# A change to a kernel

A Trainium2 kernel in raw Bass. Each change is traced through the code before it is run; then its result is given, and at the end why.

## The inputs

From the reference program:

~~~python
kernel_name = 'mk_metaformer_d1_conv_nhwc1024_r4_0f139f'
~~~

The reference program's inputs, by name, type and shape:

~~~text
x: float32 [8, 16, 16, 256]
L0_conv_Wq: float32 [256, 256]
L0_conv_bq: float32 [256]
L0_conv_Wk: float32 [256, 256]
L0_conv_bk: float32 [256]
L0_conv_Wv: float32 [256, 256]
L0_conv_bv: float32 [256]
L0_conv_Wo: float32 [256, 256]
L0_conv_bo: float32 [256]
L0_conv_sigma: float32 [1]
L0_ffn_wg: float32 [256, 8]
L0_ffn_w1: float32 [8, 256, 1024]
L0_ffn_w2: float32 [8, 1024, 256]
~~~

## The kernel

This version passes the check below. Parts that the changes do not touch are left out, as marked.

~~~python
import numpy as np
from contextlib import ExitStack
import concourse.bass as bass
from concourse import mybir
B, HH, WW, D = 8, 16, 16, 256
TB = HH * WW
N = B * TB
P = 128
DC = D // P
NT = N // P
E, F = 8, 1024
CAP = N // E
FC = F // P
EPS_C, EPS_T = 1e-6, 1e-5
COL_TOK, COL_GATE, COL_NMR, COL_RSTD = D, D + 1, D + 2, D + 3
RW = D + 4
NOWHERE = 2 * N
OFF = -1e30
# ... lines 19 to 43 stand in the diff
def wait(eng, sem, value):
    if isinstance(value, int) and value <= 0:
        return
    eng.wait_ge(sem, value)
class Chain:
    def __init__(self, eng, sem, start, steps):
        self.eng, self.sem, self.start, self.steps, self.n = eng, sem, start, steps, 0
    def mark(self, instruction):
        instruction.then_inc(self.sem, 1)
        self.n += 1
    def done(self, instruction=None):
        if instruction is not None:
            self.mark(instruction)
# ... lines 57 to 64 stand in the diff
        def sb(name, shape, dt=f32):
            return ctx.enter_context(nc.sbuf_tensor(name, shape, dt))
        def bank(name):
# ... lines 68 to 84 stand in the diff
        wg_sb = sb("wg_sb", [P, DC, E])
        sigma_sb = sb("sigma_sb", [P, 1])
        decay = sb("decay", [P, 2])
        mask_row, mask_col = sb("mask_row", [P, P]), sb("mask_col", [P, 2 * TB])
        a_sb = sb("a_sb", [P, DC, D])
        woT = sb("woT", [P, DC, D])
        mT = sb("mT", [P, DC, D])
# ... lines 92 to 98 stand in the diff
        xn = sb("xn", [P, 2, D])
        xb = [sb(f"xb{j}", [P, 2, D]) for j in range(2)]
        xT = [sb(f"xT{j}", [P, DC, TB]) for j in range(2)]
        qT = [sb(f"qT{j}", [P, DC, TB]) for j in range(2)]
        v_sb = sb("v_sb", [P, 2, D])
# ... lines 104 to 109 left out
        row = [sb(f"row{j}", [P, 2, RW]) for j in range(2)]
# ... lines 111 to 114 left out
        lmax, shifted, lexp = sb("lmax", [P, 2]), sb("shifted", [P, 2, E]), sb("lexp", [P, 2, E])
        ranked, rmax = sb("ranked", [P, 2, E]), sb("rmax", [P, 2])
        chosen = sb("chosen", [P, 2, E], bf16)
        both = sb("both", [P, E], bf16)
        before = [sb(f"before{j}", [P, E], bf16) for j in range(2)]
        gsum = sb("gsum", [P, 2])
# ... lines 121 to 132 stand in the diff
        def halves(j):
            return banks[j][:, :].rearrange("p (a b) -> p a b", a=2)
# ... lines 135 to 147 stand in the diff
        y_sent = [sem(f"y_sent{j}") for j in range(2)]
        slots_empty, empty_ready = sem("slots_empty"), sem("empty_ready")
        tables = sem("tables")
        setup_step = sem("setup_step")
        fold_a, fold_wo, fold_m, fold_b = sem("fold_a"), sem("fold_wo"), sem("fold_m"), sem("fold_b")
        a_ready, wo_ready, m_ready, b_ready = sem("a_ready"), sem("wo_ready"), sem("m_ready"), sem("b_ready")
        var_ready, rstd_ready, nmr_ready = sem("var_ready"), sem("rstd_ready"), sem("nmr_ready")
        xn_ready, xb_ready = sem("xn_ready"), sem("xb_ready")
        xT_made, xT_ready = sem("xT_made"), sem("xT_ready")
# ... lines 157 to 161 left out
        o_made, x2_ready = sem("o_made"), sem("x2_ready")
        var2_ready, rstd2_ready, xn2_ready = sem("var2_ready"), sem("rstd2_ready"), sem("xn2_ready")
        x2T_made, x2T_ready = sem("x2T_made"), sem("x2T_ready")
        logit_made, shifted_ready, lexp_ready = sem("logit_made"), sem("shifted_ready"), sem("lexp_ready")
# ... lines 166 to 174 stand in the diff
        block = ctx.enter_context(nc.Block())
        x_view = x.rearrange("b h w d -> (b h w) d").rearrange("(t p) d -> p t d", p=P)
        out_rows = out.rearrange("b h w d -> (b h w) d")
        out_view = out_rows.rearrange("(t p) d -> p t d", p=P)
        slots_view = slots.rearrange("(t p) r -> p t r", p=P)
        w1_view = w1.rearrange("e (c p) f -> e p c f", p=P)
        w2_view = w2.rearrange("e (c p) d -> e p c d", p=P)
        def matrix(w):
            return w.rearrange("(c p) d -> p c d", p=P)
        def pairs(eng, first, last, body):
            assert (last - first) % 2 == 1
            with eng.Fori(0, (last - first + 1) // 2) as turn:
                for step in range(2):
                    n = first + step
                    body(turn + n // 2, n % 2)
        def peeled(n, body, **how):
# ... lines 191 to 224 stand in the diff
            pool.wait_ge(token_ready, 1)
            nc.gpsimd.memset(empty[:, COL_TOK:COL_TOK + 1].bitcast(i32), NOWHERE).then_inc(empty_ready, 1)
            for g, (a, b) in enumerate(((0, 4), (4, NT))):
# ... lines 228 to 234 stand in the diff
                    nc.gpsimd.indirect_dma_start(
                        slots, bass.IndirectOffsetOnAxis(ap=slot[j][:, t:t + 1].bitcast(u32), axis=0),
# ... lines 237 to 253 stand in the diff
            for j in range(2):
                pool.wait_ge(x2_stored[j], 16 * (B // 2))
            def scatter_y(k, j):
                wait_apart(pool, y_ready[j], k + 1, pool_passed)
                for c in range(2):
# ... lines 259 to 265 stand in the diff
            for d in range(DC):
# ... lines 267 to 279 stand in the diff
            step.then_inc(fold_b, 1)
            def transpose_x(k, j):
                i = 2 * k + j
                pe.wait_ge(xn_ready, i + 1)
                wait(pe, xT_ready, i)
# ... lines 285 to 287 left out
                step.then_inc(xT_made, 1)
            def query(k, j):
                i = 2 * k + j
                pe.wait_ge(xT_ready, i + 1)
                wait(pe, q_ready, 2 * i)
# ... lines 293 to 296 left out
            def batch(k, j, before_it=True, next_one=True):
# ... lines 298 to 300 left out
                wait(pe, top_ready, i)
# ... lines 302 to 305 left out
                wait(pe, v_ready, i)
# ... lines 307 to 317 left out
                wait(pe, pT_ready, i)
# ... lines 319 to 322 left out
                if before_it:
                    logits(i - 1)
                pe.wait_ge(pT_ready, i + 1)
                pe.wait_ge(v_ready, i + 1)
                wait(pe, x2_ready, i)
# ... lines 328 to 346 stand in the diff
                step.then_inc(logit_made, 1)
            def counts(i, j):
                pe.wait_ge(chosen_ready, i + 1)
                nc.tensor.matmul(ps_count[:, 0, :], upper[:, :], chosen[:, 0, :], start=True, stop=False)
                nc.tensor.matmul(ps_count[:, 0, :], ones[:, :], before[j][:, :], start=False, stop=True)
                nc.tensor.matmul(ps_count[:, 1, :], upper[:, :], chosen[:, 1, :], start=True, stop=False)
                nc.tensor.matmul(ps_count[:, 1, :], ones[:, :], chosen[:, 0, :], start=False, stop=False)
                nc.tensor.matmul(ps_count[:, 1, :], ones[:, :], before[j][:, :], start=False, stop=True).then_inc(count_made, 1)
            peeled(0, transpose_x)
            pe.wait_ge(wo_ready, 1)
            for d in range(DC):
# ... lines 358 to 363 stand in the diff
            pe.wait_ge(a_ready, 1)
# ... lines 365 to 370 stand in the diff
            transpose_x2(B - 1)
            logits(B - 1)
            counts(B - 1, (B - 1) % 2)
# ... lines 374 to 403 stand in the diff
                if two_on:
                    gather_T(k + 1, j)
                expert_out(k, j)
            peeled(0, gather_T)
            peeled(1, gather_T)
# ... lines 409 to 427 stand in the diff
            nc.scalar.activation(woT[:, :, :], ps_s, ACT.Copy).then_inc(wo_ready, 1)
# ... lines 429 to 434 stand in the diff
                for d in range(DC):
# ... lines 436 to 441 stand in the diff
                    nc.scalar.activation(e_row[:, t, :], s_row[:, t, :], ACT.Exp, bias=ntop[:, 2 + t:3 + t], accum_out=esum[:, 2 + t:3 + t]).then_inc(e_ready, 1)
                if before_it:
                    transposed_x2(i - 1)
                act.wait_ge(v_made, i + 1)
                wait(act, o_made, i)
                nc.scalar.activation(v_sb[:, :, :], ps_v, ACT.Copy).then_inc(v_ready, 1)
# ... lines 448 to 450 left out
                nc.scalar.activation(pT[:, :, :], ps_pT, ACT.Copy).then_inc(pT_ready, 1)
                if before_it:
# ... lines 453 to 483 stand in the diff
            pairs(act, 0, E - 3, expert)
            peeled(E - 2, expert, two_on=False)
        @block.vector
        def _(dve):
            setup = Chain(dve, setup_step, 0, None)
# ... lines 489 to 492 left out
            def first_norm(a, b):
                for i in range(a, b):
                    if i % 4 == 0:
                        dve.wait_ge(x_in[i // 4], 16)
                    setup.mark(nc.vector.bn_stats(stats[:, i, :], x_sb[:, i, :]))
                setup.done()
                for i in range(a, b):
                    setup.mark(nc.vector.bn_aggr(mean_var[:, i, :], stats[:, i, :]))
                setup.done()
                nc.vector.tensor_scalar(var_eps[:, a:b], mean_var[:, a:b, 1], EPS_C, None, ALU.add).then_inc(var_ready, 1)
            def first_norm_offsets(g, a, b):
# ... lines 504 to 538 stand in the diff
            first_norm(4, NT)
            first_norm_offsets(1, 4, NT)
            dve.wait_ge(nmr_ready, 2)
            def maxima(k, j):
                i = 2 * k + j
                chain = Chain(dve, attn_step, 8 * i, 5)
# ... lines 545 to 553 left out
                nc.vector.tensor_scalar(ntop[:, :], top[:, :], -1.0, None, ALU.mult).then_inc(top_ready, 1)
            def probabilities(k, j):
                i = 2 * k + j
                chain = Chain(dve, attn_step, 8 * i + 4, 3)
                dve.wait_ge(e_ready, 4 * i + 4)
                chain.done(nc.vector.reciprocal(einv[:, :], esum[:, :]))
                wait(dve, pT_made, i)
# ... lines 561 to 563 left out
                own = [prob[:, t, t * P:(t + 1) * P] for t in range(2)]
                nc.vector.scalar_tensor_tensor(own[0], e_row[:, 0, :], einv[:, 2:3], own[0], ALU.mult, ALU.add).then_inc(attn_step, 1)
                nc.vector.scalar_tensor_tensor(own[1], e_row[:, 1, :], einv[:, 3:4], own[1], ALU.mult, ALU.add).then_inc(prob_ready, 1)
            def residual(k, j):
                i = 2 * k + j
# ... lines 569 to 576 stand in the diff
                    chain.mark(nc.vector.bn_stats(stats2[:, t, :], row[j][:, t, 0:D]))
                chain.done()
                dve.sem_inc(dve_passed, 1)
                for t in range(2):
                    chain.mark(nc.vector.bn_aggr(mean_var2[:, t, :], stats2[:, t, :]))
                chain.done()
                nc.vector.tensor_scalar(var_eps2[:, :], mean_var2[:, :, 1], EPS_T, None, ALU.add).then_inc(var2_ready, 1)
            def normalised(k, j):
                i = 2 * k + j
# ... lines 586 to 592 stand in the diff
                step.then_inc(xn2_ready, 1)
            def wide(a):
# ... lines 595 to 613 stand in the diff
                chain = Chain(dve, place_step, 6 * i, 6)
                dve.wait_ge(lexp_ready, i + 1)
                chain.mark(nc.vector.tensor_reduce(gsum[:, :], lexp[:, :, :], axis=AX.X, op=ALU.add))
                dve.wait_ge(count_made, i + 1)
# ... lines 618 to 621 left out
                chain.done(nc.vector.scalar_tensor_tensor(place[:, :], rmax[:, :], -float(CAP), loc[:, :], ALU.mult, ALU.add))
                nc.vector.scalar_tensor_tensor(slot[j][:, :], place[:, :], float(CAP * E - 1), over[:, :], ALU.add, ALU.add).then_inc(slot_ready, 1)
                chain.close()
            def batch(k, j, before_it=True, next_one=True):
# ... lines 626 to 633 stand in the diff
                if next_one:
                    transposed_x(*((k, 1) if j == 0 else (k + 1, 0)))
                probabilities(k, j)
# ... lines 637 to 651 stand in the diff
                                                   sl[:, bass.ds(r, 1), COL_NMR:COL_NMR + 1], ALU.mult, ALU.add)
# ... lines 653 to 659 stand in the diff
                    r = 4 * k + 2 * j + t
# ... lines 661 to 675 stand in the diff
    import concourse.bacc as bacc
# ... lines 677 to 684 stand in the diff
    slots = nc.dram_tensor("slots", [N, RW], mybir.dt.float32, kind="Internal").ap()
    out = nc.dram_tensor("out_0", [B, HH, WW, D], mybir.dt.float32, kind="ExternalOutput").ap()
    build(nc, *args, slots, out)
    r = run_bass_kernel_spmd(nc, [arrays], core_ids=[0])
    return r.results[0]["out_0"]
~~~

## The check

Each version is built for the chip and then run in the instruction-level simulator with its race detector on. The run must end, and the outputs must be finite and agree with the reference within bounds. A version can fail by a data race, a semaphore race, a deadlock, NaN or inf, wrong values, a read of memory that it has not written, or a refusal by the build. The simulator fills memory that was never written with NaN and refuses most reads of bytes that still belong to an earlier tile.

## Change 1, to the kernel above

~~~diff
--- before.py
+++ after.py
@@ -19,25 +19,18 @@
 def shape_constants():
     p = np.arange(P)
     k = np.arange(P)
+    kk = np.arange(TB)
     same_row = (p[:, None] // WW) == (k[None, :] // WW)
-    dist_row = np.where(same_row, (p[:, None] % WW - k[None, :] % WW) ** 2, 0).astype(np.float32)
-    off_row = np.where(same_row, 0.0, OFF).astype(np.float32)
-    kk = np.arange(TB)
-    dist_col, off_col = [], []
-    for t in range(TB // P):
-        q = t * P + p
-        same_col = (q[:, None] % WW) == (kk[None, :] % WW)
-        dist_col.append(np.where(same_col, (q[:, None] // WW - kk[None, :] // WW) ** 2, 0))
-        off_col.append(np.where(same_col, 0.0, OFF))
-    dist_col = np.concatenate(dist_col, 1).astype(np.float32)
-    off_col = np.concatenate(off_col, 1).astype(np.float32)
+    dist_row = np.where(same_row, (p[:, None] % WW - k[None, :] % WW) ** 2, 0)
+    same_col = (p[:, None] % WW) == (kk[None, :] % WW)
+    dist_col = [np.where(same_col, ((t * P + p[:, None]) // WW - kk[None, :] // WW) ** 2, 0) for t in range(TB // P)]
+    upper = k[:, None] <= k[None, :]
+    rank = np.tile(E - np.arange(E), (P, 2))
+    table = np.concatenate([upper, dist_row, ~same_row, *dist_col, ~same_col, rank], 1).astype(np.float16)
     ident = np.eye(P, dtype=np.float32)
-    upper = (k[:, None] <= k[None, :]).astype(np.float32)
-    rank = np.tile(E - np.arange(E), (P, 2)).astype(np.float32)
-    f = np.concatenate([ident, upper, dist_row, off_row, dist_col, off_col, rank], 1)
     token = (np.arange(NT)[None, :] * P + p[:, None]).astype(np.int32)
-    return np.ascontiguousarray(f), np.ascontiguousarray(token)
-CONST_W = 4 * P + 4 * TB + 2 * E
+    return np.ascontiguousarray(table), ident, np.ascontiguousarray(token)
+TABLE_W = 3 * P + 3 * TB + 2 * E
 def wait_apart(eng, sem, value, passed):
     wait(eng, sem, value)
     eng.sem_inc(passed, 1)
@@ -57,8 +50,8 @@
         self.eng.wait_ge(self.sem, self.start + self.n)
     def close(self):
         assert self.n == self.steps, (self.n, self.steps)
-def build(nc, x, Wq, bq, Wk, bk, Wv, bv, Wo, bo, sigma, wg, w1, w2, consts, tokens, slots, out):
-    f32, bf16, i32, u32 = mybir.dt.float32, mybir.dt.bfloat16, mybir.dt.int32, mybir.dt.uint32
+def build(nc, x, Wq, bq, Wk, bk, Wv, bv, Wo, bo, sigma, wg, w1, w2, tables_in, eye, tokens, slots, out):
+    f32, f32r, f16, bf16, i32, u32 = mybir.dt.float32, mybir.dt.float32r, mybir.dt.float16, mybir.dt.bfloat16, mybir.dt.int32, mybir.dt.uint32
     ALU, ACT, AX = mybir.AluOpType, mybir.ActivationFunctionType, mybir.AxisListType
     ctx = ExitStack()
     with ctx:
@@ -68,17 +61,17 @@
             return ctx.enter_context(nc.psum_tensor(name, [P, 512], f32))
         def sem(name):
             return ctx.enter_context(nc.semaphore(name))
-        const = sb("const", [P, CONST_W])
-        ident = const[:, 0:P]
-        upper_f = const[:, P:2 * P]
-        dist_row, off_row = const[:, 2 * P:3 * P], const[:, 3 * P:4 * P]
-        c0 = 4 * P
-        dist_col, off_col = const[:, c0:c0 + 2 * TB], const[:, c0 + 2 * TB:c0 + 4 * TB]
-        rank = const[:, c0 + 4 * TB:c0 + 4 * TB + 2 * E]
+        table = sb("table", [P, TABLE_W], f16)
+        upper_in, dist_row, far_row = (table[:, n * P:(n + 1) * P] for n in range(3))
+        dist_col, far_col = table[:, 3 * P:3 * P + 2 * TB], table[:, 3 * P + 2 * TB:3 * P + 3 * TB]
+        rank = table[:, 3 * P + 3 * TB:TABLE_W].rearrange("p (a b) -> p a b", a=2)
+        ident_sb = sb("ident", [P, P])
+        ident = ident_sb[:, :]
         token = sb("token", [P, NT], i32)
         upper = sb("upper", [P, P], bf16)
         ones = sb("ones", [P, P], bf16)
-        wq_sb, wk_sb, wv_sb, wo_sb = (sb(n, [P, DC, D]) for n in ("wq_sb", "wk_sb", "wv_sb", "wo_sb"))
+        w1_in_sb, w2_in_sb = sb("w1_in_sb", [P, DC, F]), sb("w2_in_sb", [P, FC, D])
+        wq_sb, wk_sb, wv_sb, wo_sb = (w2_in_sb[:, DC * n:DC * (n + 1), :] for n in range(4))
         bq_sb, bv_sb = sb("bq_sb", [P, DC]), sb("bv_sb", [P, DC])
         bv_wide = sb("bv_wide", [P, DC, P])
         bo_sb = sb("bo_sb", [P, D])
@@ -92,7 +85,9 @@
         qbias = sb("qbias", [P, DC])
         obias = sb("obias", [P, D])
         minus_half = sb("minus_half", [P, NT])
-        x_sb = sb("x_sb", [P, NT, D])
+        sl_sb = sb("sl", [P, NT * RW])
+        sl = sl_sb[:, :].rearrange("p (t r) -> p t r", t=NT)
+        x_sb = sl_sb[:, 0:NT * D].rearrange("p (t d) -> p t d", t=NT)
         stats = sb("stats", [P, NT, 6])
         mean_var = sb("mean_var", [P, NT, 2])
         var_eps, rstd, nmr = sb("var_eps", [P, NT]), sb("rstd", [P, NT]), sb("nmr", [P, NT])
@@ -121,12 +116,11 @@
         counted, loc, over, place = sb("counted", [P, 2, E]), sb("loc", [P, 2]), sb("over", [P, 2]), sb("place", [P, 2])
         slot = [sb(f"slot{j}", [P, 2], i32) for j in range(2)]
         empty = sb("empty", [P, RW])
-        sl = sb("sl", [P, NT, RW])
         xs = [sb(f"xs{j}", [P, 2, D]) for j in range(2)]
-        xgT = [sb(f"xgT{j}", [P, DC, CAP]) for j in range(2)]
-        w1_sb = [sb(f"w1_sb{j}", [P, DC, F]) for j in range(2)]
-        w2_sb = [sb(f"w2_sb{j}", [P, FC, D]) for j in range(2)]
-        hT = [sb(f"hT{j}", [P, FC, CAP]) for j in range(2)]
+        xg_high, xg_low = ([sb(f"xg_{n}{j}", [P, DC, CAP], f32r) for j in range(2)] for n in ("high", "low"))
+        w1_high, w1_low = ([sb(f"w1_{n}{j}", [P, DC, F], f32r) for j in range(2)] for n in ("high", "low"))
+        w2_high, w2_low = ([sb(f"w2_{n}{j}", [P, FC, D], f32r) for j in range(2)] for n in ("high", "low"))
+        h_high, h_low = ([sb(f"h_{n}{j}", [P, FC, CAP], f32r) for j in range(2)] for n in ("high", "low"))
         y = [sb(f"y{j}", [P, 2, D]) for j in range(2)]
         goal = [sb(f"goal{j}", [P, 2], i32) for j in range(2)]
         banks = [bank(f"bank{j}") for j in range(8)]
@@ -135,13 +129,14 @@
         ps_xT, ps_q, ps_s, ps_v, ps_pT, ps_o, ps_x2T = (halves(j) for j in range(7))
         ps_logit = banks[7][:, 0:2 * E].rearrange("p (a b) -> p a b", a=2)
         ps_count = banks[7][:, 2 * E:4 * E].rearrange("p (a b) -> p a b", a=2)
-        ps_h = [halves(0), halves(1)]
+        ps_h = [halves(n) for n in range(FC // 2)]
         ps_gT = halves(6)
         ps_y = [halves(4), halves(5)]
-        const_in, weights_in, small_in = sem("const_in"), sem("weights_in"), sem("small_in")
+        const_in, eye_in, weights_in, small_in = sem("const_in"), sem("eye_in"), sem("weights_in"), sem("small_in")
         x_in = [sem(f"x_in{j}") for j in range(4)]
-        w1_in = [sem(f"w1_in{j}") for j in range(2)]
-        w2_in = [sem(f"w2_in{j}") for j in range(2)]
+        w1_in, w2_in = sem("w1_in"), sem("w2_in")
+        w1_high_ready, w1_split, w2_high_ready, w2_split = (sem(n) for n in ("w1_high_ready", "w1_split", "w2_high_ready", "w2_split"))
+        row_free, y_free = sem("row_free"), sem("y_free")
         slots_in = [sem(f"slots_in{j}") for j in range(2)]
         x2_stored = [sem(f"x2_stored{j}") for j in range(2)]
         row_sent = [sem(f"row_sent{j}") for j in range(2)]
@@ -166,9 +161,9 @@
         chosen_ready, count_made, slot_ready = sem("chosen_ready"), sem("count_made"), sem("slot_ready")
         token_ready = sem("token_ready")
         attn_step, norm_step = sem("attn_step"), sem("norm_step")
-        choose_step, place_step = sem("choose_step"), sem("place_step")
+        choose_step, place_step, total_step = sem("choose_step"), sem("place_step"), sem("total_step")
         xs_ready, gT_made, gT_ready = sem("xs_ready"), sem("gT_made"), sem("gT_ready")
-        h_made, h_ready = sem("h_made"), sem("h_ready")
+        xg_split, h_made, h_high_ready, h_split = sem("xg_split"), sem("h_made"), sem("h_high_ready"), sem("h_split")
         y_made, y_ready = sem("y_made"), [sem(f"y_ready{j}") for j in range(2)]
         goal_ready = sem("goal_ready")
         pool_passed, dve_passed = sem("pool_passed"), sem("dve_passed")
@@ -191,34 +186,55 @@
             body(n // 2, n % 2, **how)
         @block.sync
         def _(sp):
-            for g in range(4):
+            sp.dma_start(x_sb[:, 0:4, :], x_view[:, 0:4, :]).then_inc(x_in[0], 16)
+            sp.dma_start(wk_sb, matrix(Wk)).then_inc(weights_in, 16)
+            sp.dma_start(wv_sb, matrix(Wv)).then_inc(weights_in, 16)
+            for g in range(1, 4):
                 sp.dma_start(x_sb[:, 4 * g:4 * g + 4, :], x_view[:, 4 * g:4 * g + 4, :]).then_inc(x_in[g], 16)
+            sp.sem_inc(row_free, 4)
+            sp.wait_ge(xT_made, 1)
             sp.wait_ge(empty_ready, 1)
             sp.dma_start(slots_view, empty[:, None, :].to_broadcast([P, NT, RW])).then_inc(slots_empty, 16)
-            for e in range(2):
-                sp.dma_start(w1_sb[e][:, :, :], w1_view[e]).then_inc(w1_in[e], 16)
-                sp.dma_start(w2_sb[e][:, :, :], w2_view[e]).then_inc(w2_in[e], 16)
+            sp.dma_start(w1_in_sb[:, :, :], w1_view[0]).then_inc(w1_in, 16)
+            sp.wait_ge(fold_m, 1)
+            sp.dma_start(w2_in_sb[:, :, :], w2_view[0]).then_inc(w2_in, 16)
             def store_x2(k, j):
                 sp.wait_ge(x2_ready, 2 * k + j + 1)
                 sp.dma_start(out_view[:, bass.ds(4 * k + 2 * j, 2), :], row[j][:, :, 0:D]).then_inc(x2_stored[j], 16)
-            pairs(sp, 0, B - 1, store_x2)
-            for j in range(2):
-                sp.wait_ge(row_sent[j], 32 * (B // 2))
+                sp.wait_ge(x2_stored[j], 16 * (k + 1))
+                sp.sem_inc(row_free, 1)
+                sp.wait_ge(row_sent[j], 32 * (k + 1))
+                sp.sem_inc(row_free, 1)
+            peeled(0, store_x2)
+            sp.wait_ge(w1_split, 1)
+            sp.dma_start(w1_in_sb[:, :, :], w1_view[1]).then_inc(w1_in, 16)
+            sp.wait_ge(w2_split, 1)
+            sp.dma_start(w2_in_sb[:, :, :], w2_view[1]).then_inc(w2_in, 16)
+            pairs(sp, 1, B - 2, store_x2)
+            peeled(B - 1, store_x2)
             def load_slots(k, j):
                 wait(sp, slots_in[j], 16 * k)
                 sp.dma_start(sl[:, bass.ds(4 * k + 2 * j, 2), :], slots_view[:, bass.ds(4 * k + 2 * j, 2), :]).then_inc(slots_in[j], 16)
             peeled(0, load_slots)
             peeled(1, load_slots)
+            sp.wait_ge(w1_split, 2)
+            sp.dma_start(w1_in_sb[:, :, :], w1_view[2]).then_inc(w1_in, 16)
             pairs(sp, 2, E - 1, load_slots)
-            def load_weights(k, j):
-                sp.wait_ge(h_made, (FC // 2) * (2 * k + j - 1))
-                sp.dma_start(w1_sb[j][:, :, :], w1_view[2 * k + j]).then_inc(w1_in[j], 16)
-                sp.wait_ge(y_made, 2 * k + j - 1)
-                sp.dma_start(w2_sb[j][:, :, :], w2_view[2 * k + j]).then_inc(w2_in[j], 16)
-            pairs(sp, 2, E - 1, load_weights)
+            sp.sem_inc(y_free, 2)
+            def load_weights(k, j, w1_too=True):
+                e = 2 * k + j
+                sp.wait_ge(w2_split, e)
+                sp.dma_start(w2_in_sb[:, :, :], w2_view[e]).then_inc(w2_in, 16)
+                if w1_too:
+                    sp.wait_ge(w1_split, e + 1)
+                    sp.dma_start(w1_in_sb[:, :, :], w1_view[e + 1]).then_inc(w1_in, 16)
+                sp.wait_ge(y_sent[j], 32 * k)
+                sp.sem_inc(y_free, 1)
+            pairs(sp, 2, E - 3, load_weights)
+            peeled(E - 2, load_weights)
+            peeled(E - 1, load_weights, w1_too=False)
             for j in range(2):
                 sp.wait_ge(y_sent[j], 32 * (E // 2))
-                sp.wait_ge(x2_stored[j], 16 * (B // 2))
         @block.gpsimd
         def _(pool):
             nc.gpsimd.memset(empty[:, :], 0.0).then_inc(token_ready, 1)
@@ -228,7 +244,6 @@
                 pool.wait_ge(var_ready, g + 1)
                 nc.gpsimd.tensor_tensor(rstd[:, a:b], var_eps[:, a:b], minus_half[:, a:b], ALU.pow).then_inc(rstd_ready, 1)
             pool.wait_ge(b_ready, 1)
-            pool.wait_ge(slots_empty, 16)
             def scatter_rows(k, j):
                 wait_apart(pool, slot_ready, 2 * k + j + 1, pool_passed)
                 for t in range(2):
@@ -237,17 +252,21 @@
                         row[j][:, t, :], None, bounds_check=N - 1, oob_is_err=False).then_inc(row_sent[j], 16)
             def batch(k, j, before_it=True):
                 i = 2 * k + j
-                wait(pool, x2_ready, i - 1)
                 nc.gpsimd.tensor_tensor(xb[j][:, :, :], x_sb[:, bass.ds(4 * k + 2 * j, 2), :],
                                         obias[:, None, :].to_broadcast([P, 2, D]), ALU.add).then_inc(xb_ready, 1)
-                if before_it:
-                    if j == 1:
-                        scatter_rows(k, 0)
-                    else:
-                        scatter_rows(k - 1, 1)
                 pool.wait_ge(var2_ready, i + 1)
                 nc.gpsimd.tensor_tensor(row[j][:, :, COL_RSTD], var_eps2[:, :], minus_half[:, 0:2], ALU.pow).then_inc(rstd2_ready, 1)
+                if before_it:
+                    scatter_rows(*((k, 0) if j == 1 else (k - 1, 1)))
+            def split_w2(n, j):
+                pool.wait_ge(w2_high_ready, n + 1)
+                for part in range(2):
+                    half = slice(part * FC // 2, (part + 1) * FC // 2)
+                    step = nc.gpsimd.tensor_tensor(w2_low[j][:, half, :], w2_in_sb[:, half, :], w2_high[j][:, half, :].bitcast(f32), ALU.subtract)
+                step.then_inc(w2_split, 1)
             peeled(0, batch, before_it=False)
+            split_w2(0, 0)
+            pool.wait_ge(slots_empty, 16)
             pairs(pool, 1, B - 2, batch)
             peeled(B - 1, batch)
             scatter_rows(B // 2 - 1, 1)
@@ -259,7 +278,12 @@
                     nc.gpsimd.indirect_dma_start(
                         out_rows, bass.IndirectOffsetOnAxis(ap=goal[j][:, c:c + 1].bitcast(u32), axis=0),
                         y[j][:, c, :], None, bounds_check=N - 1, oob_is_err=False).then_inc(y_sent[j], 16)
-            pairs(pool, 0, E - 1, scatter_y)
+            def expert(k, j):
+                split_w2(2 * k + j + 1, 1 - j)
+                scatter_y(k, j)
+            pairs(pool, 0, E - 3, expert)
+            peeled(E - 2, expert)
+            peeled(E - 1, scatter_y)
         @block.tensor
         def _(pe):
             pe.wait_ge(weights_in, 64)
@@ -267,13 +291,12 @@
                 for c in range(DC):
                     step = nc.tensor.matmul(ps_q[:, d, :], wq_sb[:, c, d * P:(d + 1) * P], wk_sb[:, c, :], start=c == 0, stop=c == DC - 1)
             step.then_inc(fold_a, 1)
-            pe.wait_ge(const_in, 32)
+            pe.wait_ge(eye_in, 16)
             for c in range(DC):
                 for m in range(DC):
                     step = nc.tensor.transpose(ps_s[:, m, c * P:(c + 1) * P], wo_sb[:, c, m * P:(m + 1) * P], ident)
             step.then_inc(fold_wo, 1)
             pe.wait_ge(small_in, 80)
-            pe.wait_ge(tables, 1)
             for d in range(DC):
                 for c in range(DC):
                     step = nc.tensor.matmul(banks[7][:, 4 * E + d:4 * E + d + 1], wk_sb[:, c, d * P:(d + 1) * P], bq_sb[:, c:c + 1], start=c == 0, stop=c == DC - 1)
@@ -328,19 +351,17 @@
                 for t in range(2):
                     for c in range(2):
                         step = nc.tensor.matmul(ps_o[:, t, :], pT[:, c, t * P:(t + 1) * P], v_sb[:, c, :], start=c == 0, stop=c == 1)
+                    if t == 0 and before_it:
+                        counts(i - 1, 1 - j)
                 step.then_inc(o_made, 1)
-                if before_it:
-                    counts(i - 1, 1 - j)
             def transpose_x2(i):
                 pe.wait_ge(xn2_ready, i + 1)
-                wait(pe, x2T_ready, i)
                 for t in range(2):
                     for c in range(DC):
                         step = nc.tensor.transpose(ps_x2T[:, c, t * P:(t + 1) * P], xn2[:, t, c * P:(c + 1) * P], ident)
                 step.then_inc(x2T_made, 1)
             def logits(i):
                 pe.wait_ge(x2T_ready, i + 1)
-                wait(pe, slot_ready, i)
                 for t in range(2):
                     for c in range(DC):
                         step = nc.tensor.matmul(ps_logit[:, t, :], x2T[:, c, t * P:(t + 1) * P], wg_sb[:, c, :], start=c == 0, stop=c == DC - 1)
@@ -358,6 +379,7 @@
                 for m in range(DC):
                     step = nc.tensor.matmul(ps_v[:, d, :], wv_sb[:, m, d * P:(d + 1) * P], woT[:, m, :], start=m == 0, stop=m == DC - 1)
             step.then_inc(fold_m, 1)
+            pe.wait_ge(tables, 1)
             for m in range(DC):
                 step = nc.tensor.matmul(banks[5][:, 0:D], bv_wide[:, m, :], woT[:, m, :], start=m == 0, stop=m == DC - 1)
             step.then_inc(fold_b, 1)
@@ -365,6 +387,7 @@
             peeled(0, query)
             pe.wait_ge(m_ready, 1)
             pe.wait_ge(b_ready, 1)
+            pe.wait_ge(tables, 2)
             peeled(0, batch, before_it=False)
             pairs(pe, 1, B - 2, batch)
             peeled(B - 1, batch, next_one=False)
@@ -374,30 +397,37 @@
             def gather_T(k, j):
                 e = 2 * k + j
                 pe.wait_ge(xs_ready, e + 1)
-                wait(pe, gT_ready, e)
+                wait(pe, xg_split, e)
                 for t in range(2):
                     for c in range(DC):
                         step = nc.tensor.transpose(ps_gT[:, c, t * P:(t + 1) * P], xs[j][:, t, c * P:(c + 1) * P], ident)
                 step.then_inc(gT_made, 1)
+            def three_passes(out_ap, stationary, moving, start, stop):
+                (a_high, a_low), (b_high, b_low) = stationary, moving
+                nc.tensor.matmul(out_ap, a_high, b_high, start=start, stop=False)
+                nc.tensor.matmul(out_ap, a_high, b_low, start=False, stop=False)
+                return nc.tensor.matmul(out_ap, a_low, b_high, start=False, stop=stop)
             def hidden(k, j):
                 e = 2 * k + j
-                pe.wait_ge(w1_in[j], 16 * (k + 1))
-                pe.wait_ge(gT_ready, e + 1)
+                pe.wait_ge(w1_split, e + 1)
+                pe.wait_ge(xg_split, e + 1)
                 for q in range(FC // 2):
-                    wait(pe, h_ready, (FC // 2) * e + q - 1)
+                    wait(pe, h_split, (FC // 2) * (e - 1) + q + 1)
                     for u in range(2):
-                        f = 2 * q + u
+                        f = slice((2 * q + u) * P, (2 * q + u + 1) * P)
                         for c in range(DC):
-                            step = nc.tensor.matmul(ps_h[q % 2][:, u, :], w1_sb[j][:, c, f * P:(f + 1) * P], xgT[j][:, c, :], start=c == 0, stop=c == DC - 1)
+                            step = three_passes(ps_h[q][:, u, :], (w1_high[j][:, c, f], w1_low[j][:, c, f]),
+                                                (xg_high[j][:, c, :], xg_low[j][:, c, :]), c == 0, c == DC - 1)
                     step.then_inc(h_made, 1)
             def expert_out(k, j):
                 e = 2 * k + j
-                pe.wait_ge(w2_in[j], 16 * (k + 1))
-                pe.wait_ge(h_ready, (FC // 2) * (e + 1))
-                wait(pe, y_ready[j], k)
-                for t in range(2):
+                pe.wait_ge(w2_split, e + 1)
+                pe.wait_ge(h_split, (FC // 2) * (e + 1))
+                for t in range(2):
+                    own = slice(t * P, (t + 1) * P)
                     for f in range(FC):
-                        step = nc.tensor.matmul(ps_y[j][:, t, :], hT[j][:, f, t * P:(t + 1) * P], w2_sb[j][:, f, :], start=f == 0, stop=f == FC - 1)
+                        step = three_passes(ps_y[j][:, t, :], (h_high[j][:, f, own], h_low[j][:, f, own]),
+                                            (w2_high[j][:, f, :], w2_low[j][:, f, :]), f == 0, f == FC - 1)
                 step.then_inc(y_made, 1)
             def expert(k, j, two_on=True):
                 hidden(*((k, 1) if j == 0 else (k + 1, 0)))
@@ -409,19 +439,31 @@
             peeled(0, hidden)
             pairs(pe, 0, E - 3, expert)
             peeled(E - 2, expert, two_on=False)
+            pe.wait_ge(y_ready[1], E // 2 - 1)
             peeled(E - 1, expert_out)
         @block.scalar
         def _(act):
-            for dst, src in ((wq_sb, Wq), (wk_sb, Wk), (wo_sb, Wo), (wv_sb, Wv)):
-                act.dma_start(dst[:, :, :], matrix(src)).then_inc(weights_in, 16)
-            act.dma_start(const[:, :], consts).then_inc(const_in, 16)
-            act.dma_start(token[:, :], tokens).then_inc(const_in, 16)
+            act.dma_start(wq_sb, matrix(Wq)).then_inc(weights_in, 16)
+            act.dma_start(ident_sb[:, :], eye).then_inc(eye_in, 16)
+            act.dma_start(wo_sb, matrix(Wo)).then_inc(weights_in, 16)
             with nc.allow_non_contiguous_dma(reason="bias columns of 128"):
                 act.dma_start(bq_sb[:, :], bq.rearrange("(c p) -> p c", p=P)).then_inc(small_in, 16)
                 act.dma_start(bv_sb[:, :], bv.rearrange("(c p) -> p c", p=P)).then_inc(small_in, 16)
             act.dma_start(sigma_sb[:, :], sigma[None, :].to_broadcast([P, 1])).then_inc(small_in, 16)
             act.dma_start(bo_sb[:, :], bo[None, :].to_broadcast([P, D])).then_inc(small_in, 16)
             act.dma_start(wg_sb[:, :, :], wg.rearrange("(c p) e -> p c e", p=P)).then_inc(small_in, 16)
+            act.dma_start(table[:, :], tables_in).then_inc(const_in, 16)
+            act.dma_start(token[:, :], tokens).then_inc(const_in, 16)
+            def normalised_x(k, j):
+                i = 2 * k + j
+                wait(act, xT_made, i)
+                for t in range(2):
+                    r = 4 * k + 2 * j + t
+                    step = nc.scalar.activation(xn[:, t, :], x_sb[:, bass.ds(r, 1), :], ACT.Identity,
+                                                scale=rstd[:, bass.ds(r, 1)], bias=nmr[:, bass.ds(r, 1)])
+                step.then_inc(xn_ready, 1)
+            act.wait_ge(nmr_ready, 1)
+            peeled(0, normalised_x)
             act.wait_ge(fold_a, 1)
             nc.scalar.activation(a_sb[:, :, :], ps_q, ACT.Copy).then_inc(a_ready, 1)
             act.wait_ge(fold_wo, 1)
@@ -429,6 +471,7 @@
             act.wait_ge(fold_m, 1)
             nc.scalar.activation(mT[:, :, :], ps_v, ACT.Copy).then_inc(m_ready, 1)
             act.wait_ge(b_ready, 1)
+            act.wait_ge(nmr_ready, 2)
             def query(k, j):
                 i = 2 * k + j
                 act.wait_ge(q_made, i + 1)
@@ -436,6 +479,8 @@
                     nc.scalar.activation(qT[j][:, d, :], ps_q[:, d, :], ACT.Identity, bias=qbias[:, d:d + 1]).then_inc(q_ready, 1)
             def batch(k, j, before_it=True, next_one=True):
                 i = 2 * k + j
+                if next_one:
+                    normalised_x(*((k, 1) if j == 0 else (k + 1, 0)))
                 act.wait_ge(top_ready, i + 1)
                 for t in range(2):
                     nc.scalar.activation(e_col[:, t, :], s_col[:, t, :], ACT.Exp, bias=ntop[:, t:t + 1], accum_out=esum[:, t:t + 1]).then_inc(e_ready, 1)
@@ -453,31 +498,46 @@
                     gate_exp(i - 1)
             def transposed_x2(i):
                 act.wait_ge(x2T_made, i + 1)
-                wait(act, logit_made, i)
                 nc.scalar.activation(x2T[:, :, :], ps_x2T, ACT.Copy).then_inc(x2T_ready, 1)
             def gate_exp(i):
                 act.wait_ge(shifted_ready, i + 1)
                 nc.scalar.activation(lexp[:, :, :], shifted[:, :, :], ACT.Exp).then_inc(lexp_ready, 1)
+            def split_w(high, loaded, raw, ready, n, j):
+                act.wait_ge(loaded, 16 * (n + 1))
+                parts = raw.shape[1] // 2
+                for part in range(2):
+                    half = slice(part * parts, (part + 1) * parts)
+                    step = nc.scalar.activation(high[j][:, half, :], raw[:, half, :], ACT.Copy)
+                step.then_inc(ready, 1)
+            def split_w1(n, j):
+                split_w(w1_high, w1_in, w1_in_sb, w1_high_ready, n, j)
+            def split_w2(n, j):
+                split_w(w2_high, w2_in, w2_in_sb, w2_high_ready, n, j)
             peeled(0, query)
             peeled(0, batch, before_it=False)
+            split_w1(0, 0)
+            split_w2(0, 0)
             pairs(act, 1, B - 2, batch)
             peeled(B - 1, batch, next_one=False)
             transposed_x2(B - 1)
             gate_exp(B - 1)
             def gathered_T(k, j):
                 act.wait_ge(gT_made, 2 * k + j + 1)
-                wait(act, h_made, (FC // 2) * (2 * k + j - 1))
-                nc.scalar.activation(xgT[j][:, :, :], ps_gT, ACT.Copy).then_inc(gT_ready, 1)
-            def hidden(k, j):
-                e = 2 * k + j
-                wait(act, y_made, e - 1)
+                nc.scalar.activation(xg_high[j][:, :, :], ps_gT, ACT.Copy).then_inc(gT_ready, 1)
+            def hidden(k, j, w2_next=None):
+                e = 2 * k + j
                 for q in range(FC // 2):
                     act.wait_ge(h_made, (FC // 2) * e + q + 1)
-                    nc.scalar.activation(hT[j][:, 2 * q:2 * q + 2, :], ps_h[q % 2], ACT.Relu).then_inc(h_ready, 1)
+                    nc.scalar.activation(h_high[j][:, 2 * q:2 * q + 2, :], ps_h[q], ACT.Relu).then_inc(h_high_ready, 1)
+                    if q == 1 and w2_next:
+                        split_w2(*w2_next)
             def expert(k, j, two_on=True):
-                hidden(*((k, 1) if j == 0 else (k + 1, 0)))
+                e = 2 * k + j
+                hidden(*((k, 1) if j == 0 else (k + 1, 0)), w2_next=(e + 1, 1 - j))
                 if two_on:
                     gathered_T(k + 1, j)
+                    split_w1(e + 2, j)
+            split_w1(1, 1)
             peeled(0, gathered_T)
             peeled(1, gathered_T)
             peeled(0, hidden)
@@ -504,35 +564,29 @@
                 dve.wait_ge(rstd_ready, g + 1)
                 nc.vector.scalar_tensor_tensor(nmr[:, a:b], mean_var[:, a:b, 0], -1.0, rstd[:, a:b], ALU.mult, ALU.mult).then_inc(nmr_ready, 1)
             first_norm(0, 4)
+            first_norm_offsets(0, 0, 4)
             dve.wait_ge(small_in, 80)
             for c in range(DC):
-                setup.mark(nc.vector.tensor_scalar(bv_wide[:, c, :], bv_wide[:, c, :], bv_sb[:, c:c + 1], None, ALU.mult))
+                step = nc.vector.tensor_scalar(bv_wide[:, c, :], bv_wide[:, c, :], bv_sb[:, c:c + 1], None, ALU.mult)
+            step.then_inc(tables, 1)
             dve.wait_ge(const_in, 32)
-            nc.vector.tensor_copy(upper[:, :], upper_f).then_inc(tables, 1)
+            setup.mark(nc.vector.tensor_scalar(mask_row[:, :], far_row, OFF, None, ALU.mult))
+            for t in range(2):
+                setup.mark(nc.vector.tensor_scalar(mask_col[:, t * TB:(t + 1) * TB], far_col, OFF, None, ALU.mult))
+            setup.mark(nc.vector.tensor_copy(upper[:, :], upper_in))
             setup.done(nc.vector.tensor_tensor(decay[:, 0:1], sigma_sb[:, :], sigma_sb[:, :], ALU.mult))
             setup.done(nc.vector.reciprocal(decay[:, 1:2], decay[:, 0:1]))
             setup.done(nc.vector.tensor_scalar(decay[:, 0:1], decay[:, 1:2], -0.5, None, ALU.mult))
-            setup.mark(nc.vector.scalar_tensor_tensor(mask_row[:, :], dist_row, decay[:, 0:1], off_row, ALU.mult, ALU.add))
-            setup.mark(nc.vector.scalar_tensor_tensor(mask_col[:, :], dist_col, decay[:, 0:1], off_col, ALU.mult, ALU.add))
-            first_norm_offsets(0, 0, 4)
+            setup.mark(nc.vector.scalar_tensor_tensor(mask_row[:, :], dist_row, decay[:, 0:1], mask_row[:, :], ALU.mult, ALU.add))
+            setup.mark(nc.vector.scalar_tensor_tensor(mask_col[:, :], dist_col, decay[:, 0:1], mask_col[:, :], ALU.mult, ALU.add))
             dve.wait_ge(fold_b, 1)
-            setup.mark(nc.vector.tensor_copy(qbias[:, :], banks[7][:, 4 * E:4 * E + DC]))
-            def normalised_x(k, j):
-                i = 2 * k + j
-                wait(dve, xT_made, i)
-                for t in range(2):
-                    r = 4 * k + 2 * j + t
-                    step = nc.vector.tensor_scalar(xn[:, t, :], x_sb[:, bass.ds(r, 1), :], rstd[:, bass.ds(r, 1)],
-                                                   nmr[:, bass.ds(r, 1)], ALU.mult, ALU.add)
-                step.then_inc(xn_ready, 1)
+            nc.vector.tensor_copy(qbias[:, :], banks[7][:, 4 * E:4 * E + DC]).then_inc(tables, 1)
             def transposed_x(k, j):
                 i = 2 * k + j
                 dve.wait_ge(xT_made, i + 1)
                 wait(dve, v_made, i - 1)
                 wait(dve, s_made, i - 1)
                 nc.vector.tensor_copy(xT[j][:, :, :], ps_xT).then_inc(xT_ready, 1)
-            dve.wait_ge(nmr_ready, 1)
-            peeled(0, normalised_x)
             peeled(0, transposed_x)
             dve.wait_ge(fold_b, 2)
             nc.vector.scalar_tensor_tensor(obias[:, :], banks[5][:, 0:D], 2.0, bo_sb[:, :], ALU.mult, ALU.add).then_inc(b_ready, 1)
@@ -569,8 +623,7 @@
                 chain = Chain(dve, norm_step, 5 * i, 4)
                 dve.wait_ge(o_made, i + 1)
                 dve.wait_ge(xb_ready, i + 1)
-                wait(dve, x2_stored[j], 16 * k)
-                wait(dve, row_sent[j], 32 * k)
+                dve.wait_ge(row_free, 2 * i + 2)
                 nc.vector.tensor_tensor(row[j][:, :, 0:D], ps_o, xb[j][:, :, :], ALU.add).then_inc(x2_ready, 1)
                 dve.wait_ge(x2_ready, i + 1)
                 for t in range(2):
@@ -586,7 +639,6 @@
                 chain = Chain(dve, norm_step, 5 * i + 4, 1)
                 dve.wait_ge(rstd2_ready, i + 1)
                 chain.done(nc.vector.scalar_tensor_tensor(row[j][:, :, COL_NMR], mean_var2[:, :, 0], -1.0, row[j][:, :, COL_RSTD], ALU.mult, ALU.mult))
-                wait(dve, x2T_made, i)
                 for t in range(2):
                     step = nc.vector.tensor_scalar(xn2[:, t, :], row[j][:, t, 0:D], row[j][:, t, COL_RSTD:COL_RSTD + 1],
                                                    row[j][:, t, COL_NMR:COL_NMR + 1], ALU.mult, ALU.add)
@@ -595,19 +647,21 @@
                 return a.unsqueeze(2).to_broadcast([P, 2, E])
             def choose(k, j):
                 i = 2 * k + j
-                chain = Chain(dve, choose_step, 6 * i, 6)
+                chain = Chain(dve, choose_step, 4 * i, 4)
                 dve.wait_ge(logit_made, i + 1)
                 chain.done(nc.vector.tensor_reduce(lmax[:, :], ps_logit, axis=AX.X, op=ALU.max))
                 nc.vector.tensor_tensor(shifted[:, :, :], ps_logit, wide(lmax[:, :]), ALU.subtract).then_inc(shifted_ready, 1)
                 dve.wait_ge(shifted_ready, i + 1)
-                chain.done(nc.vector.scalar_tensor_tensor(ranked[:, :, :], shifted[:, :, :], 0.0, rank.rearrange("p (a b) -> p a b", a=2), ALU.is_equal, ALU.mult))
+                chain.done(nc.vector.scalar_tensor_tensor(ranked[:, :, :], shifted[:, :, :], 0.0, rank, ALU.is_equal, ALU.mult))
                 chain.done(nc.vector.tensor_reduce(rmax[:, :], ranked[:, :, :], axis=AX.X, op=ALU.max))
-                nc.vector.tensor_tensor(chosen[:, :, :], rank.rearrange("p (a b) -> p a b", a=2), wide(rmax[:, :]), ALU.is_equal).then_inc(chosen_ready, 1)
-                wait(dve, count_made, i)
-                dve.wait_ge(chosen_ready, i + 1)
+                nc.vector.tensor_tensor(chosen[:, :, :], rank, wide(rmax[:, :]), ALU.is_equal).then_inc(chosen_ready, 1)
+                chain.mark(nc.vector.tensor_copy(row[j][:, :, COL_TOK].bitcast(i32), token[:, bass.ds(4 * k + 2 * j, 2)]))
+                chain.close()
+            def running_totals(k, j):
+                i = 2 * k + j
+                chain = Chain(dve, total_step, 2 * i, 2)
                 chain.done(nc.vector.tensor_tensor(both[:, :], chosen[:, 0, :], chosen[:, 1, :], ALU.add))
-                chain.done(nc.vector.tensor_tensor(before[1 - j][:, :], before[j][:, :], both[:, :], ALU.add))
-                chain.mark(nc.vector.tensor_copy(row[j][:, :, COL_TOK].bitcast(i32), token[:, bass.ds(4 * k + 2 * j, 2)]))
+                chain.mark(nc.vector.tensor_tensor(before[1 - j][:, :], before[j][:, :], both[:, :], ALU.add))
                 chain.close()
             def place_rows(k, j):
                 i = 2 * k + j
@@ -626,8 +680,6 @@
                 kb, jb = (k, 0) if j == 1 else (k - 1, 1)
                 if before_it:
                     residual(kb, jb)
-                if next_one:
-                    normalised_x(*((k, 1) if j == 0 else (k + 1, 0)))
                 maxima(k, j)
                 if before_it:
                     normalised(kb, jb)
@@ -637,15 +689,10 @@
                 if before_it:
                     choose(kb, jb)
                     place_rows(kb, jb)
-            peeled(0, batch, before_it=False)
-            pairs(dve, 1, B - 2, batch)
-            peeled(B - 1, batch, next_one=False)
-            for part in (residual, normalised, choose, place_rows):
-                peeled(B - 1, part)
+                    running_totals(kb, jb)
             def gathered(k, j):
                 e = 2 * k + j
                 dve.wait_ge(slots_in[j], 16 * (k + 1))
-                wait(dve, gT_made, e - 1)
                 for t in range(2):
                     r = 4 * k + 2 * j + t
                     step = nc.vector.tensor_scalar(xs[j][:, t, :], sl[:, bass.ds(r, 1), 0:D], sl[:, bass.ds(r, 1), COL_RSTD:COL_RSTD + 1],
@@ -653,7 +700,7 @@
                 step.then_inc(xs_ready, 1)
             def output_rows(k, j):
                 e = 2 * k + j
-                wait(dve, y_sent[j], 32 * k)
+                dve.wait_ge(y_free, e + 1)
                 nc.vector.tensor_copy(goal[j][:, :], sl[:, bass.ds(4 * k + 2 * j, 2), COL_TOK].bitcast(i32)).then_inc(goal_ready, 1)
                 dve.wait_ge(y_made, e + 1)
                 for t in range(2):
@@ -661,15 +708,43 @@
                     step = nc.vector.scalar_tensor_tensor(y[j][:, t, :], ps_y[j][:, t, :], sl[:, bass.ds(r, 1), COL_GATE:COL_GATE + 1],
                                                           sl[:, bass.ds(r, 1), 0:D], ALU.mult, ALU.add)
                 step.then_inc(y_ready[j], 1)
+            def split_w1(n, j):
+                dve.wait_ge(w1_high_ready, n + 1)
+                for c in range(DC):
+                    step = nc.vector.tensor_tensor(w1_low[j][:, c, :], w1_in_sb[:, c, :], w1_high[j][:, c, :].bitcast(f32), ALU.subtract)
+                step.then_inc(w1_split, 1)
+            def gathered_low(k, j):
+                dve.wait_ge(gT_ready, 2 * k + j + 1)
+                nc.vector.tensor_tensor(xg_low[j][:, :, :], ps_gT, xg_high[j][:, :, :].bitcast(f32), ALU.subtract).then_inc(xg_split, 1)
+            def hidden_low(k, j):
+                e = 2 * k + j
+                for q in range(FC // 2):
+                    dve.wait_ge(h_high_ready, (FC // 2) * e + q + 1)
+                    nc.vector.scalar_tensor_tensor(h_low[j][:, 2 * q:2 * q + 2, :], ps_h[q], 0.0,
+                                                   h_high[j][:, 2 * q:2 * q + 2, :].bitcast(f32), ALU.max, ALU.subtract).then_inc(h_split, 1)
             def expert(k, j, two_on=True):
                 if two_on:
                     gathered(k + 1, j)
+                hidden_low(*((k, 1) if j == 0 else (k + 1, 0)))
+                if two_on:
+                    gathered_low(k + 1, j)
+                    split_w1(2 * k + j + 2, j)
                 output_rows(k, j)
-            peeled(0, gathered)
-            peeled(1, gathered)
+            peeled(0, batch, before_it=False)
+            split_w1(0, 0)
+            pairs(dve, 1, B - 2, batch)
+            peeled(B - 1, batch, next_one=False)
+            for part in (residual, normalised, choose, place_rows):
+                peeled(B - 1, part)
+            split_w1(1, 1)
+            for n in range(2):
+                peeled(n, gathered)
+            for n in range(2):
+                peeled(n, gathered_low)
+            peeled(0, hidden_low)
             pairs(dve, 0, E - 3, expert)
             peeled(E - 2, expert, two_on=False)
-            peeled(E - 1, expert, two_on=False)
+            peeled(E - 1, output_rows)
 _INS = ["x", "L0_conv_Wq", "L0_conv_bq", "L0_conv_Wk", "L0_conv_bk", "L0_conv_Wv", "L0_conv_bv", "L0_conv_Wo",
         "L0_conv_bo", "L0_conv_sigma", "L0_ffn_wg", "L0_ffn_w1", "L0_ffn_w2"]
 def kernel(**inputs):
@@ -677,8 +752,8 @@
     from concourse.bass_utils import run_bass_kernel_spmd
     nc = bacc.Bacc("TRN2", target_bir_lowering=False, num_devices=1)
     arrays, args = {}, []
-    table, token = shape_constants()
-    for name, a in [(n, inputs[n]) for n in _INS] + [("consts", table), ("tokens", token)]:
+    table, ident, token = shape_constants()
+    for name, a in [(n, inputs[n]) for n in _INS] + [("tables", table), ("eye", ident), ("tokens", token)]:
         a = np.ascontiguousarray(a)
         arrays[f"in_{name}"] = a
         args.append(nc.dram_tensor(f"in_{name}", a.shape, mybir.dt.from_np(a.dtype), kind="ExternalInput").ap())
~~~

### Trace

1. Hunks in order.
   - Constants become one f16 `table` plus `ident`.
   - `wq_sb..wo_sb` become slices of `w2_in_sb`. `x_sb` aliases `sl_sb`.
   - Expert operands become f32r high/low pairs. `ps_h` takes banks 0-3.
   - New semaphores include the splits, `row_free`, `y_free`, `total_step`; `w1_in`, `w2_in` become single ones.
   - SP stores, loads and credits are rewritten. Pool scatters after the pow and makes `w2_low`.
   - PE drops waits on `x2T_ready`, `slot_ready` and `y_ready`, moves `counts`, and does three passes.
   - ACT takes `normalised_x` and the high parts.
   - DVE rebuilds the masks, moves `running_totals`, and makes the low parts.

2. Table. Width is 128+128+128+256+256+256+16 = 1168 = `3*P+3*TB+2*E`. Distances reach at most 225, flags are 0/1 and ranks 1..8, all exact in f16. `same_col` is shared by both t because 128 is a multiple of 16. OFF is multiplied on DVE into fp32 masks; the `setup.done` calls on `decay` wait for those marks before the in-place update. Values stay the same.

3. Space. The large parts are 2336 table, 16384 staging, 16640 `sl`, 32768 each for w1, w2 and h, 8192 for xg, 4096 each for xs and y, and 16384 for xn/xb/xT/qT/v. With the remaining printed buffers and about 14.5 KB for the left-out lines, the sum is near 200,400 bytes against about 212,800. The margin exceeds 5 KiB, though some lines are not printed.

4. Is `w2_in_sb` overwritten while weights are still read? The load of `w2_view[0]` waits `fold_m` 1. On PE, `fold_a`, the Wo transposes and the bq matmul precede it, and the Trainium skill's PSUM page says matmuls start and complete in program order. All four weights are finished. The `weights_in` wait is 64 over four DMAs, two on SP and two on ACT.

5. Is `x_sb` overwritten by `load_slots`? SP first finishes `store_x2(7)`, which needs `x2_ready` 8. `residual(7)` waited `xb_ready` 8 and `o_made` 8, so Pool's and ACT's last reads are over. SP also saw both `row_sent` at 128, so the scatters into `slots` have landed. Closed.

6. `row_free`: start 4; after store n it is 2n+6. `residual(i)` needs 2i+2: i=0 needs 2, i=1 needs 4, i=2 needs 6 (store 0 done), i=7 needs 16 (store 5 done). Cycle? `residual(2)` sits in DVE batch 3 and needs scatter 0. Pool issues scatter 0 in batch 1 after `var2_ready` 2, which comes from DVE batch 2, and `slot_ready` 1 comes from DVE batch 1. No cycle. The full `row_sent` value is taken before that j is issued again, so partial counts cannot mix.

7. Weights in the attention phase. SP stalls after store 0 on `w1_split` 1 and `w2_split` 1. DVE does `split_w1(0,0)` before batch 1; ACT supplies it from `w1_in` 16, issued early. Pool does `split_w2(0,0)` before batch 1, fed by ACT right after its w1 split. All progress without store 1.

8. Setup. `qbias` has no chain mark now. ACT's `query(0)` follows `b_ready`, raised by a later DVE instruction than the copy. PE's first rewrite of bank 7 comes after `tables` 2. The `bv_wide` matmul waits `tables` 1. `normalised_x` on ACT uses pointer scale and bias, which the ScalarE page allows. `rstd` is covered by `nmr_ready`, since DVE waited on `rstd_ready` first.

9. Removed waits in attention.
   - `xn2`: `normalised(i)` follows `choose(i-1)`, which waited `logit_made` i, after the PE transpose i-1.
   - `ps_x2T`: PE logits i-1 already waited `x2T_ready` i.
   - Bank 7: logits i need `xn2_ready` i+1, issued on DVE after `place_rows(i-1)`.
   - `x2T`: transpose i follows logits i-1 on PE.
   - `xb[j]`: Pool's batch i-1 waited `var2_ready` i, after residual i-1.

10. Moved counts. `counts(i-1)` sits between two closed groups of bank 5 and writes bank 7, so no open accumulation loses its bits. It needs `chosen_ready` i, from DVE batch i, which does not wait for that `o_made`. `running_totals(i-1)` follows `place_rows`, which waited `count_made` i. The next `counts` waits `chosen_ready` i+1, later on DVE. Totals run 0..6, as `counts(7)` needs. `total_step` adds 2 per call; `choose_step` adds 3 done and 1 mark = 4.

11. Expert weights. w1 loads 0, 1, 2, then e+1 for e=2..6, giving 3..7. Splits are 0, 1, then e+2 for e=0..5. w2 loads 0, 1, then 2..7; splits are 0, then e+1 for e=0..6. Each reload waits for the low split, which itself waits for the high, so one transfer at a time feeds `w1_in` and `w2_in`.
   - Is `w2_high[j]` for e+1 written under `expert_out(e-1)`? ACT waits `h_made` 4(e+1)+2, after that output on PE.
   - Is `w1_high[j]` for e+2 written under `hidden(e)`? `gathered_T(e+2)` waited a transpose issued after `hidden(e+1)`.

12. PSUM in the experts. Bank q is reused after `h_split` 4(e-1)+q+1: e=1, q=0 waits 1; e=7, q=3 waits 28. The low part follows `h_high_ready`, so ACT is finished too. Does `expert_out(e)` overwrite `ps_y[j]` still being read? It waits `h_split` 4(e+1), whose `hidden_low(e)` lies in DVE expert e-1, after `output_rows(e-2)`. Bank 6 waits `xg_split` e. `xs[j]` is rewritten after `gathered_low(e)`, which implies the transpose ended.

13. `y_free`: 2 at first, e+1 after `load_weights(e)`. e=2 needs 3 and follows `y_sent[0]` 32; e=7 needs 8 and follows `y_sent[1]` 96. Cycle? `split_w1(4)` in DVE expert 2 needs w1 load 4, in `load_weights(3)`; that needs `w2_split` 3, `w1_split` 4 and the scatter of expert 0, all from earlier trips. No circle.

14. Operands. Both sides of each expert matmul are f32r, written as f32r by ACT, DVE or Pool; Pool touches only SBUF. High×high, high×low and low×high leave only a tiny low×low term. Every group has one start and one stop.

15. Forecast. The riskiest new access is the unguarded `ps_y[j]` write, closed by `pe.wait_ge(h_split, (FC // 2) * (e + 1))`. The residual doubts are build strictness on ACT's `[P,1,D]` register-offset input and the unprinted buffers. A pass is expected.

Verdict before the run: it passes the check (chance of passing: 80 in 100).

### Result

The version passed the check.

## Why change 1 passed

A near version failed with a data race:

~~~text
RaceCondition: Single-core race (core 0)
READ(bv_wide) without proper synchronization with prior op WRITE(bv_wide) which is DVE instruction #15, but this READ is only synchronized with DVE instructions through #14.
Prior Instruction I-1436 : DVE TensorScalarPtr wait:S[small_in]>=80 out=[dt.float32@bv_wide_set:[[256, 128], [1, 128]]] in=[dt.float32@bv_wide_set:[[256, 128], [1, 128]], dt.float32@bv_sb_set:[[2, 128], [1, 1]]] op0=AluOpType.mult reverse0=False op1=AluOpType.bypass reverse1=False apply_transpose=False is_tensor_scalar_addr=False is_scalar_tensor_tensor=False is_tensor_tensor_scan=False negate_second_output=False  update:S[setup_step]++1
[cut]
~~~

From that version to this one:

~~~diff
--- before.py
+++ after.py
@@ -192,5 +192,5 @@
             for g in range(1, 4):
                 sp.dma_start(x_sb[:, 4 * g:4 * g + 4, :], x_view[:, 4 * g:4 * g + 4, :]).then_inc(x_in[g], 16)
-            sp.sem_inc(row_free, 2)
+            sp.sem_inc(row_free, 4)
             sp.wait_ge(xT_made, 1)
             sp.wait_ge(empty_ready, 1)
@@ -203,4 +203,5 @@
                 sp.dma_start(out_view[:, bass.ds(4 * k + 2 * j, 2), :], row[j][:, :, 0:D]).then_inc(x2_stored[j], 16)
                 sp.wait_ge(x2_stored[j], 16 * (k + 1))
+                sp.sem_inc(row_free, 1)
                 sp.wait_ge(row_sent[j], 32 * (k + 1))
                 sp.sem_inc(row_free, 1)
@@ -379,4 +380,5 @@
                     step = nc.tensor.matmul(ps_v[:, d, :], wv_sb[:, m, d * P:(d + 1) * P], woT[:, m, :], start=m == 0, stop=m == DC - 1)
             step.then_inc(fold_m, 1)
+            pe.wait_ge(tables, 1)
             for m in range(DC):
                 step = nc.tensor.matmul(banks[5][:, 0:D], bv_wide[:, m, :], woT[:, m, :], start=m == 0, stop=m == DC - 1)
@@ -386,4 +388,5 @@
             pe.wait_ge(m_ready, 1)
             pe.wait_ge(b_ready, 1)
+            pe.wait_ge(tables, 2)
             peeled(0, batch, before_it=False)
             pairs(pe, 1, B - 2, batch)
@@ -565,5 +568,6 @@
             dve.wait_ge(small_in, 80)
             for c in range(DC):
-                setup.mark(nc.vector.tensor_scalar(bv_wide[:, c, :], bv_wide[:, c, :], bv_sb[:, c:c + 1], None, ALU.mult))
+                step = nc.vector.tensor_scalar(bv_wide[:, c, :], bv_wide[:, c, :], bv_sb[:, c:c + 1], None, ALU.mult)
+            step.then_inc(tables, 1)
             dve.wait_ge(const_in, 32)
             setup.mark(nc.vector.tensor_scalar(mask_row[:, :], far_row, OFF, None, ALU.mult))
@@ -620,5 +624,5 @@
                 dve.wait_ge(o_made, i + 1)
                 dve.wait_ge(xb_ready, i + 1)
-                dve.wait_ge(row_free, i + 1)
+                dve.wait_ge(row_free, 2 * i + 2)
                 nc.vector.tensor_tensor(row[j][:, :, 0:D], ps_o, xb[j][:, :, :], ALU.add).then_inc(x2_ready, 1)
                 dve.wait_ge(x2_ready, i + 1)
~~~

It holds. The place where it could most easily have broken is the fold of `bv_wide` on PE, because the old early `tables` wait was removed. In this version the second `bv_wide` multiply on DVE carries `step.then_inc(tables, 1)`, and PE has `pe.wait_ge(tables, 1)` directly before the `bv_wide[:, m, :]` matmuls. The count cannot be met by anything earlier: the only other `tables` increment rides the `qbias` copy, later on DVE.

In the near version both multiplies only did `setup.mark`, and PE had no `tables` wait there. Its message names exactly that pair: I-1436 writes `bv_wide` with `update:S[setup_step]++1`, and the read is ordered only through DVE #14 while the write is #15. PE waits on no `setup_step` value in the printed lines.

The rule comes from the Trainium skill: engines run apart and synchronize only through semaphores; the message shows that in the near version PE's read was not ordered behind DVE's last write of `bv_wide`. The kernel before the change had `pe.wait_ge(tables, 1)` on PE after its `small_in` wait, met by the `upper` copy, which DVE issued after the multiplies.

The near version's other differences (`row_free` credits and the later `pe.wait_ge(tables, 2)`) are not named by the message; their effect alone was not run.

On a chip. No chip run of this version is shown, and a pass in the simulator leaves that open.

The trace in hindsight. The forecast was right. Step 8 decided it: "The `bv_wide` matmul waits `tables` 1", though it did not go through the increment behind that value. Step 13's "all from earlier trips" holds on a recount: `w2_split` 3 is the third split, `split_w2(2, 0)` in Pool's expert trip 1, `w1_split` 4 is `split_w1(3, 1)` in DVE's trip 1, and the scatter of expert 0 is in Pool's trip 0. Step 3's "near 200,400" rested on left-out lines and a guess; the pass settles that the buffers fit, and that the `[P,1,D]` input of ACT is accepted.

To carry over. When a setup wait is moved or removed, list every buffer it covered, here `bv_wide` beside `upper` among them, and find for each what orders the reader behind its last write, such as the increment on that write, or on a later compute instruction of the same engine, and the reader's wait on that count, or a wait on an engine that waited for it first, as with `rstd` and `nmr_ready`.
